# A change to a kernel

A Trainium2 kernel in Tile for eight cores. Each change is traced through the code before it is run; then its result is given, and at the end why.

## The reference

~~~python
import numpy as np
import jax
import jax.numpy as jnp
def _softmax(x, axis=-1):
    return jax.nn.softmax(x, axis=axis)
def _gelu(x):
    return jax.nn.gelu(x, approximate=True)
def _silu(x):
    return jax.nn.silu(x)
def _sigmoid(x):
    return jax.nn.sigmoid(x)
def _layernorm(x, axis=-1, eps=1e-05):
    m = jnp.mean(x, axis=axis, keepdims=True)
    v = jnp.var(x, axis=axis, keepdims=True)
    return (x - m) / jnp.sqrt(v + eps)
def _scatter_add(tgt, idx, src, axis=0):
    return tgt.at[idx].add(src)
def _segment_sum(src, seg, n):
    return jax.ops.segment_sum(src, seg, n)
kernel_name = 'mk_recurrent_d1_jaxref_r4_062429'
def setup_float32(seed: int=0):
    np.random.seed(seed)
    _w = jnp.asarray
    def _L0_attn_setup():
        import jax, jax.numpy as jnp
        import numpy as np
        DIM = 256
        NUM_HEADS = 16
        DIM_HEAD = DIM // NUM_HEADS
        NORM = DIM_HEAD ** (-0.5)
        key = jax.random.key(0)
        k0, k1, k2, k3 = jax.random.split(key, 4)
        B, N = (2, 512)
        x = jax.random.normal(k0, (B, N, DIM), dtype=jnp.float32)
        Wq = jax.random.normal(k1, (NUM_HEADS, DIM_HEAD, DIM_HEAD), dtype=jnp.float32) * DIM_HEAD ** (-0.5)
        Wp = jax.random.normal(k2, (DIM, DIM), dtype=jnp.float32) * DIM ** (-0.5)
        bp = jax.random.normal(k3, (DIM,), dtype=jnp.float32) * 0.01
        return {'x': x, 'Wq': Wq, 'Wp': Wp, 'bp': bp}
    _L0_attn_in = _L0_attn_setup()
    def _L0_ffn_setup():
        import jax, jax.numpy as jnp
        import numpy as np
        import math
        BETA = 0.9
        THRESHOLD = 1.0
        NUM_STEPS = 5
        ALPHA = 2.0
        @jax.custom_vjp
        def spike_fn(u):
            return (u > 0).astype(u.dtype)
        def _spike_fwd(u):
            return (spike_fn(u), u)
        def _spike_bwd(u, g):
            s = jnp.pi / 2.0 * ALPHA * u
            return (g * (ALPHA / 2.0) / (1.0 + s * s),)
        spike_fn.defvjp(_spike_fwd, _spike_bwd)
        key = jax.random.key(0)
        k1, k2, k3 = jax.random.split(key, 3)
        n_embd = 256
        x = jax.random.normal(k1, (4, 512, n_embd), dtype=jnp.float32)
        W_fc = jax.random.normal(k2, (4 * n_embd, n_embd), dtype=jnp.float32) / math.sqrt(n_embd)
        W_proj = jax.random.normal(k3, (n_embd, 4 * n_embd), dtype=jnp.float32) / math.sqrt(4 * n_embd)
        return {'x': x, 'W_fc': W_fc, 'W_proj': W_proj}
    _L0_ffn_in = _L0_ffn_setup()
    _d = {'L0_attn_x': _L0_attn_in['x'], 'L0_attn_Wq': _L0_attn_in['Wq'], 'L0_attn_Wp': _L0_attn_in['Wp'], 'L0_attn_bp': _L0_attn_in['bp'], 'L0_ffn_W_fc': _L0_ffn_in['W_fc'], 'L0_ffn_W_proj': _L0_ffn_in['W_proj']}
    _x0 = _d['L0_attn_x']
    _d['L0_attn_x'] = jax.random.normal(jax.random.fold_in(jax.random.key(0), 1), (16, 1024, 256), dtype=_x0.dtype)
    del _x0
    return _d
def reference_float32(L0_attn_x, L0_attn_Wq, L0_attn_Wp, L0_attn_bp, L0_ffn_W_fc, L0_ffn_W_proj):
    def _L0_attn_ref(x, Wq, Wp, bp):
        import jax, jax.numpy as jnp
        import numpy as np
        DIM = 256
        NUM_HEADS = 16
        DIM_HEAD = DIM // NUM_HEADS
        NORM = DIM_HEAD ** (-0.5)
        B, N, D = x.shape
        xh = x.reshape(B, N, NUM_HEADS, DIM_HEAD)
        q = jnp.einsum('bnhd,hed->bnhe', xh, Wq)
        scores = jnp.einsum('bnhe,bmhe->bhnm', q, q)
        scores = scores / NORM
        attn = jax.nn.softmax(scores, axis=-1)
        res = jnp.einsum('bhnm,bmhe->bnhe', attn, q)
        y = res.reshape(B, N, D)
        y = y @ Wp.T + bp
        return y
    def _L0_ffn_ref(x, W_fc, W_proj):
        import jax, jax.numpy as jnp
        import numpy as np
        import math
        BETA = 0.9
        THRESHOLD = 1.0
        NUM_STEPS = 5
        ALPHA = 2.0
        @jax.custom_vjp
        def spike_fn(u):
            return (u > 0).astype(u.dtype)
        def _spike_fwd(u):
            return (spike_fn(u), u)
        def _spike_bwd(u, g):
            s = jnp.pi / 2.0 * ALPHA * u
            return (g * (ALPHA / 2.0) / (1.0 + s * s),)
        spike_fn.defvjp(_spike_fwd, _spike_bwd)
        h = jnp.square(jax.nn.relu(jnp.einsum('bsd,fd->bsf', x, W_fc)))
        y = jnp.einsum('bsf,df->bsd', h, W_proj)
        def step(mem, _):
            reset = jax.lax.stop_gradient(spike_fn(mem - THRESHOLD))
            mem_new = BETA * mem + y - reset * THRESHOLD
            spk = spike_fn(mem_new - THRESHOLD)
            return (mem_new, spk)
        mem0 = jnp.zeros_like(y)
        _, spks = jax.lax.scan(step, mem0, None, length=NUM_STEPS)
        return jnp.sum(spks, axis=0) / NUM_STEPS
    x = L0_attn_x
    xn = _layernorm(x, axis=-1)
    s = _L0_attn_ref(xn, L0_attn_Wq, L0_attn_Wp, L0_attn_bp)
    g = _silu(_L0_ffn_ref(xn, L0_ffn_W_fc, L0_ffn_W_proj))
    x = x + s * g
    return x
_drawn_inputs = setup_float32
def setup_float32(seed=0):
    import zlib
    import numpy as np
    out = dict(_drawn_inputs(seed))
    spreads = {}
    factors = {'L0_attn_bp': 8.0}
    for name, (base, spread) in spreads.items():
        noise = np.random.default_rng([zlib.crc32(name.encode()), seed]).standard_normal(out[name].shape)
        drawn = base * np.exp(spread * noise) if base else spread * noise
        out[name] = jnp.asarray(drawn.astype(out[name].dtype))
    for name, factor in factors.items():
        out[name] = (out[name] * factor).astype(out[name].dtype)
    return out
def setup_inputs():
    return {k: jnp.asarray(v).astype(jnp.bfloat16) for k, v in setup_float32(0).items()}
def reference(**inputs):
    out = reference_float32(**{k: v.astype(jnp.float32) for k, v in inputs.items()})
    return jax.tree.map(lambda v: v.astype(jnp.bfloat16), out)
~~~

## The kernel

This version passes the check below.

~~~python
import concourse.bass as bass
from concourse import mybir
from concourse.masks import make_identity
A = mybir.ActivationFunctionType
O = mybir.AluOpType
BF = mybir.dt.bfloat16
F32 = mybir.dt.float32
I32 = mybir.dt.int32
AX = mybir.AxisListType
LIMIT = 129.0
CHUNKS = [(0, 0, 512), (0, 512, 512), (1, 0, 512), (1, 512, 256), (1, 768, 128), (1, 896, 128)]
def input_shard_spec():
    return {"L0_attn_x": (("core_a", "core_b", "hbm"), None, None)}
def kernel(tc, ins, outs):
    nc = tc.nc
    x, wq, wp, bp = ins["L0_attn_x"], ins["L0_attn_Wq"], ins["L0_attn_Wp"], ins["L0_attn_bp"]
    wfc, wpj = ins["L0_ffn_W_fc"], ins["L0_ffn_W_proj"]
    out = outs[0]
    PS = bass.MemoryType.PSUM
    with (
        nc.allow_low_precision(reason="bf16 operands of matmuls"),
        tc.tile_pool(name="one", bufs=1) as one,
        tc.tile_pool(name="work", bufs=2) as work,
        tc.tile_pool(name="big", bufs=1) as big,
        tc.tile_pool(name="rp", bufs=3) as rp,
        tc.tile_pool(name="ep", bufs=8) as ep,
        tc.tile_pool(name="ps_s", bufs=2, space=PS) as ps_s,
        tc.tile_pool(name="ps_o", bufs=1, space=PS) as ps_o,
        tc.tile_pool(name="ps_m", bufs=1, space=PS) as ps_m,
    ):
        xs = one.tile([128, 2, 8, 256], BF, name="xs")
        xv = [x[b, :, :].rearrange("(p j) d -> p j d", j=8) for b in range(2)]
        wq_s = one.tile([128, 2, 16], BF, name="wq_s")
        nc.sync.dma_start(out=xs[:, 0, 0:4, :], in_=xv[0][:, 0:4, :])
        nc.scalar.dma_start(out=wq_s[:], in_=wq[:, :, :].rearrange("(a h) e d -> (h e) a d", a=2))
        nc.sync.dma_start(out=xs[:, 0, 4:8, :], in_=xv[0][:, 4:8, :])
        wfc_s = one.tile([128, 8, 256], BF, name="wfc_s")
        wpj_s = one.tile([128, 2, 1024], BF, name="wpj_s")
        wp_s = one.tile([128, 2, 256], BF, name="wp_s")
        bp_s = one.tile([128, 256], BF, name="bp_s")
        def late_loads():
            for t in (xs[:, 1, 0, 0:1], wfc_s[:, 0, 0:1], wpj_s[:, 0, 0:1], wp_s[:, 0, 0:1]):
                nc.gpsimd.tensor_copy(out=t, in_=qt[:, 0, 0, 0:1])
            nc.sync.dma_start(out=xs[:, 1], in_=xv[1])
            nc.sync.dma_start(out=wfc_s[:], in_=wfc[:, :].rearrange("(c p) d -> p c d", p=128))
            nc.sync.dma_start(out=wpj_s[:], in_=wpj[:, :].rearrange("(c p) f -> p c f", p=128))
            nc.sync.dma_start(out=wp_s[:], in_=wp[:, :].rearrange("(c p) d -> p c d", p=128))
            nc.gpsimd.memset(bp_s[:], 0.0)
            nc.sync.dma_start(out=bp_s[0:1, :], in_=bp[:].unsqueeze(0))
        nc.scalar.preload_act_table(A.Sqrt)
        eps = one.tile([128, 1], F32, name="eps")
        nc.gpsimd.memset(eps[:], 1e-5)
        ident = one.tile([128, 128], BF, name="ident")
        make_identity(nc, ident[:])
        bmask = one.tile([128, 8, 16], BF, name="bmask")
        nc.gpsimd.memset(bmask[:], 1.0)
        nc.gpsimd.affine_select(out=bmask[:], in_=bmask[:], compare_op=O.is_ge, fill=0.0,
                                base=0, pattern=[[-16, 8], [0, 16]], channel_multiplier=1)
        nc.gpsimd.affine_select(out=bmask[:], in_=bmask[:], compare_op=O.is_ge, fill=0.0,
                                base=15, pattern=[[16, 8], [0, 16]], channel_multiplier=-1)
        wblk = one.tile([128, 4, 4, 32], BF, name="wblk")
        nc.gpsimd.memset(wblk[:], 0.0)
        sel = one.tile([128, 128], BF, name="sel")
        nc.gpsimd.memset(sel[:], 0.0)
        bias_k = one.tile([128, 1], F32, name="bias_k")
        rowmask = one.tile([128, 1], F32, name="rowmask")
        nc.gpsimd.memset(rowmask[:], 0.0)
        for j in range(4):
            nc.gpsimd.memset(sel[32 * j:32 * j + 32, 32 * j + 16:32 * j + 17], -1.0)
            nc.gpsimd.memset(bias_k[32 * j:32 * j + 32, :], 1.0)
            nc.gpsimd.memset(bias_k[32 * j:32 * j + 16, :], 0.0)
            nc.gpsimd.memset(rowmask[32 * j:32 * j + 16, :], 1.0)
        ones1 = one.tile([128, 128], BF, name="ones1")
        va = one.tile([128, 2, 8, 16, 32], BF, name="va")
        def va_pad(b):
            nc.gpsimd.memset(va[:, b, :, :, 16:32].bitcast(F32), 0.0)
            nc.gpsimd.memset(va[:, b, :, :, 16:17], 1.0)
        def late_constants():
            nc.gpsimd.memset(ones1[:], 0.0)
            nc.gpsimd.memset(ones1[0:1, :], 1.0)
            nc.gpsimd.memset(cneg[:].bitcast(F32), 0.0)
            va_pad(1)
        def soon():
            return tc.high_priority(300)
        def misc(shape, dt):
            return ps_m.tile(shape, dt, name="m", tag="m")
        wexp = one.tile([128, 2, 8, 16], BF, name="wexp")
        wv = one.tile([128, 2, 128], BF, name="wv")
        def build_wq():
            pw = misc([128, 2, 128], BF)
            for a in range(2):
                nc.gpsimd.tensor_tensor(out=wexp[:, a], in0=wq_s[:, a, :].unsqueeze(1).broadcast_to([128, 8, 16]), in1=bmask[:], op=O.mult)
                nc.tensor.transpose(pw[:, a, :], wexp[:, a].rearrange("p h d -> p (h d)"), ident[:])
            nc.scalar.copy(out=wv[:], in_=pw[:])
            for a in range(2):
                nc.gpsimd.tensor_copy(out=wblk[:, 2 * a:2 * a + 2, :, 0:16],
                                      in_=wv[:, a, :].rearrange("p (g h e) -> p g h e", g=2, h=4))
        xnt = one.tile([128, 2, 2, 1024], BF, name="xnt")
        def ln_stats(b, st, js=range(8)):
            if js[0] == 0:
                st["stats"] = work.tile([128, 8, 6], F32, name="stats")
                st["mv"] = work.tile([128, 8, 2], F32, name="mv")
            for j in js:
                nc.vector.bn_stats(out=st["stats"][:, j, :], in_=xs[:, b, j, :])
            for j in js:
                nc.vector.bn_aggr(out=st["mv"][:, j, :], in_=st["stats"][:, j, :])
        def ln_rstd(b, st):
            mv = st["mv"]
            v = work.tile([128, 8], F32, name="v")
            y = work.tile([128, 8], F32, name="rstd")
            nv = work.tile([128, 8], F32, name="nv")
            nmr = work.tile([128, 8], F32, name="nmr")
            ii = work.tile([128, 8], I32, name="ii")
            tt = work.tile([128, 8], F32, name="tt")
            nc.vector.tensor_scalar(out=v[:], in0=mv[:, :, 1], scalar1=1e-5, scalar2=None, op0=O.add)
            nc.vector.tensor_scalar(out=ii[:], in0=v[:].bitcast(I32), scalar1=1, scalar2=None, op0=O.logical_shift_right)
            nc.vector.tensor_scalar(out=y[:].bitcast(I32), in0=ii[:], scalar1=-1.0, scalar2=float(0x5F3759DF), op0=O.mult, op1=O.add)
            nc.vector.tensor_scalar(out=nv[:], in0=v[:], scalar1=-0.5, scalar2=None, op0=O.mult)
            for _ in range(3):
                nc.vector.tensor_tensor(out=tt[:], in0=y[:], in1=y[:], op=O.mult)
                nc.vector.tensor_tensor(out=tt[:], in0=tt[:], in1=nv[:], op=O.mult)
                nc.vector.scalar_tensor_tensor(out=y[:], in0=tt[:], scalar=1.5, in1=y[:], op0=O.add, op1=O.mult)
            nc.vector.scalar_tensor_tensor(out=nmr[:], in0=mv[:, :, 0], scalar=-1.0, in1=y[:], op0=O.mult, op1=O.mult)
            st["rstd"], st["nmr"] = y, nmr
            st["xn"] = big.tile([128, 8, 256], BF, name="xn")
        def ln_rstd_act(st, js):
            if js[0] == 0:
                for n in ("std", "rstd", "nmr"):
                    st[n] = work.tile([128, 8], F32, name=n)
                st["xn"] = big.tile([128, 8, 256], BF, name="xn")
            sl = slice(js[0], js[-1] + 1)
            nc.scalar.activation(st["std"][:, sl], st["mv"][:, sl, 1], A.Sqrt, bias=eps[:])
            nc.vector.reciprocal(out=st["rstd"][:, sl], in_=st["std"][:, sl])
            nc.vector.scalar_tensor_tensor(out=st["nmr"][:, sl], in0=st["mv"][:, sl, 0], scalar=-1.0, in1=st["rstd"][:, sl], op0=O.mult, op1=O.mult)
        def ln_apply(b, st, js, eng):
            for j in js:
                if eng is nc.scalar:
                    nc.scalar.activation(st["xn"][:, j, :], xs[:, b, j, :], A.Identity, scale=st["rstd"][:, j:j + 1], bias=st["nmr"][:, j:j + 1])
                else:
                    eng.tensor_scalar(out=st["xn"][:, j, :], in0=xs[:, b, j, :], scalar1=st["mv"][:, j, 0:1], scalar2=st["rstd"][:, j:j + 1],
                                      op0=O.subtract, op1=O.mult)
        def ln_transpose(b, st, a, ps, eng, js=range(8)):
            for j in js:
                nc.tensor.transpose(ps[:, j, :], st["xn"][:, j, 128 * a:128 * a + 128], ident[:])
            o, i = xnt[:, b, a, 128 * js[0]:128 * js[-1] + 128], ps[:, js[0]:js[-1] + 1, :].rearrange("p j t -> p (j t)")
            if eng is nc.scalar:
                nc.scalar.copy(out=o, in_=i)
            else:
                nc.vector.tensor_copy(out=o, in_=i)
        kt = one.tile([128, 2, 4, 1024], BF, name="kt")
        qt = one.tile([128, 2, 4, 1024], BF, name="qt")
        def proj_k(b, g, c, eng, ps=None):
            cs = slice(512 * c, 512 * c + 512)
            pk = ps if ps is not None else misc([128, 512], F32)[:]
            nc.tensor.matmul(pk, lhsT=wblk[:, g].rearrange("p h e -> p (h e)"), rhs=xnt[:, b, g // 2, cs], start=True, stop=True)
            if eng is nc.scalar:
                nc.scalar.activation(kt[:, b, g, cs], pk, A.Identity, bias=bias_k[:])
            else:
                with soon():
                    nc.vector.tensor_scalar(out=kt[:, b, g, cs], in0=pk, scalar1=bias_k[:], scalar2=None, op0=O.add)
        qmin = one.tile([128, 2, 4, 2], F32, name="qmin")
        sqs = {}
        def square(b, g, c, eng):
            sq = work.tile([128, 512], BF, name="sq")
            cs = slice(512 * c, 512 * c + 512)
            with soon():
                eng.tensor_tensor(out=sq[:], in0=kt[:, b, g, cs], in1=kt[:, b, g, cs], op=O.mult)
            sqs[b, g, c] = sq
        def proj_q(b, g, c, ps=None):
            cs = slice(512 * c, 512 * c + 512)
            pq = ps if ps is not None else misc([128, 512], F32)[:]
            nc.tensor.matmul(pq, lhsT=wblk[:, g].rearrange("p h e -> p (h e)"), rhs=xnt[:, b, g // 2, cs], start=True, stop=False)
            nc.tensor.matmul(pq, lhsT=sel[:], rhs=sqs.pop((b, g, c))[:], start=False, stop=True)
            with soon():
                nc.vector.tensor_scalar(out=qt[:, b, g, cs], in0=pq, scalar1=0.0, scalar2=None, op0=O.add, op1=O.min, accum_out=qmin[:, b, g, c:c + 1])
        flag = one.tile([1, 8], I32, name="flag")
        m128 = one.tile([128, 8], BF, name="m128")
        m1 = one.tile([1, 8], F32, name="m1")
        cmax = one.tile([128, 8, 4, 2], F32, name="cmax")
        cneg = one.tile([128, 8, 128], BF, name="cneg")
        chi = one.tile([128, 8, 4], F32, name="chi")
        checks = []
        def check(b, gs):
            s = len(checks)
            checks.append((b, gs))
            nc.vector.tensor_reduce(out=m128[:, s:s + 1], in_=qmin[:, b, gs[0]:gs[-1] + 1, :], axis=AX.XY, op=O.min)
            pm = misc([1, 128], BF)
            nc.tensor.transpose(pm[:], m128[:, s:s + 1], ident[:])
            with soon():
                nc.vector.tensor_reduce(out=m1[:, s:s + 1], in_=pm[:], axis=AX.X, op=O.min)
            nc.vector.tensor_scalar(out=flag[:, s:s + 1], in0=m1[:, s:s + 1], scalar1=-16.0 - LIMIT, scalar2=None, op0=O.is_lt)
        def true_max(s):
            b, gs = checks[s]
            for g in gs:
                for j in range(8):
                    for h in range(4):
                        for mh in range(2):
                            ps = misc([128, 512], F32)
                            rows = slice(32 * h, 32 * h + 16)
                            nc.tensor.matmul(ps[:], lhsT=qt[rows, b, g, 128 * j:128 * j + 128], rhs=kt[rows, b, g, 512 * mh:512 * mh + 512], start=True, stop=True)
                            nc.vector.tensor_reduce(out=cmax[:, j, h, mh:mh + 1], in_=ps[:], axis=AX.X, op=O.max)
                nc.vector.tensor_reduce(out=chi[:], in_=cmax[:], axis=AX.X, op=O.max)
                cv = cneg[:].rearrange("p j (h e) -> p j h e", e=32)
                nc.vector.tensor_scalar(out=cv[:, :, :, 16], in0=chi[:], scalar1=-1.0, scalar2=None, op0=O.mult)
                nc.vector.scalar_tensor_tensor(out=cv[:, :, :, 17], in0=chi[:], scalar=-1.0, in1=cv[:, :, :, 16], op0=O.mult, op1=O.subtract)
                for j in range(8):
                    pt = misc([128, 128], BF)
                    nc.tensor.transpose(pt[:], cneg[:, j, :], ident[:])
                    qs = qt[:, b, g, 128 * j:128 * j + 128]
                    nc.vector.scalar_tensor_tensor(out=qs, in0=qs, scalar=rowmask[:], in1=pt[:], op0=O.mult, op1=O.add)
        def guard(s):
            fl = flag[0:1, s:s + 1]
            unsafe = nc.values_load(fl, engines=(mybir.EngineType.PE, mybir.EngineType.DVE), min_val=0, max_val=1)
            with tc.If(unsafe, preferred_fallthrough_block=False):
                true_max(s)
        def proj_v(b, a, q, eng, ps=None):
            pv = ps if ps is not None else misc([128, 4, 128], F32)[:]
            for k in range(4):
                j = 4 * q + k
                nc.tensor.matmul(pv[:, k, :], lhsT=xnt[:, b, a, 128 * j:128 * j + 128], rhs=wv[:, a, :], start=True, stop=True)
            o, i = va[:, b, 4 * q:4 * q + 4, 8 * a:8 * a + 8, 0:16], pv.rearrange("p k (h e) -> p k h e", h=8)
            if eng is nc.scalar:
                nc.scalar.copy(out=o, in_=i)
            else:
                with soon():
                    nc.vector.tensor_copy(out=o, in_=i)
        wfct = one.tile([128, 2, 1024], BF, name="wfct")
        wpjt = one.tile([128, 8, 256], BF, name="wpjt")
        wpt = one.tile([128, 2, 256], BF, name="wpt")
        def load_wfc(a):
            pt = misc([128, 8, 128], BF)
            for c in range(8):
                nc.tensor.transpose(pt[:, c, :], wfc_s[:, c, 128 * a:128 * a + 128], ident[:])
            nc.vector.tensor_copy(out=wfct[:, a, :], in_=pt[:].rearrange("p c f -> p (c f)"))
        def load_wpj(a):
            pt = misc([128, 8, 128], BF)
            for c in range(8):
                nc.tensor.transpose(pt[:, c, :], wpj_s[:, a, 128 * c:128 * c + 128], ident[:])
            nc.vector.tensor_copy(out=wpjt[:, :, 128 * a:128 * a + 128], in_=pt[:])
        def load_wp():
            pt = misc([128, 2, 2, 128], BF)
            for a in range(2):
                for c in range(2):
                    nc.tensor.transpose(pt[:, a, c, :], wp_s[:, c, 128 * a:128 * a + 128], ident[:])
            nc.vector.tensor_copy(out=wpt[:], in_=pt[:].rearrange("p a c d -> p a (c d)"))
        gate = one.tile([128, 16, 256], BF, name="gate")
        fst = {}
        def ffn_fc(b, c, f):
            if f == 0:
                fst["h"] = work.tile([128, 8, 512], BF, name="h")
            h = fst["h"]
            ph = misc([128, 512], F32)
            for a in range(2):
                nc.tensor.matmul(ph[:], lhsT=wfct[:, a, 128 * f:128 * f + 128], rhs=xnt[:, b, a, 512 * c:512 * c + 512], start=(a == 0), stop=(a == 1))
            r = rp.tile([128, 512], F32, name="r")
            with soon():
                nc.vector.tensor_scalar(out=r[:], in0=ph[:], scalar1=0.0, scalar2=None, op0=O.max)
            nc.gpsimd.tensor_tensor(out=h[:, f, :], in0=r[:], in1=r[:], op=O.mult)
        def ffn_y(b, c, k, part):
            h = fst["h"]
            if part == 0:
                fst["py"] = misc([128, 2, 256], F32)
            py = fst["py"]
            i = part // 2
            for f in range(4 * (part % 2), 4 * (part % 2) + 4):
                nc.tensor.matmul(py[:, i, :], lhsT=h[:, f, 128 * (2 * k + i):128 * (2 * k + i) + 128], rhs=wpjt[:, f, :], start=(f == 0), stop=(f == 7))
        def ffn_y2(b, c, k):
            py = fst["py"]
            y = work.tile([128, 512], F32, name="y")
            with soon():
                nc.vector.tensor_copy(out=y[:], in_=py[:].rearrange("p a d -> p (a d)"))
            cnt = work.tile([128, 512], BF, name="cnt")
            st = {"y": y, "mem": y, "cnt": cnt}
            vq.append((lif_start, (st,)))
            for _ in range(4):
                for i in range(3):
                    vq.append((lif_step, (st, i)))
            vq.append((lif_gate, (st, b, c, k)))
            blocks.append(st)
        def lif_start(st):
            nc.vector.tensor_scalar(out=st["cnt"][:], in0=st["y"][:], scalar1=1.0, scalar2=None, op0=O.is_gt)
        def lif_step(st, i):
            y, mem, cnt = st["y"], st["mem"], st["cnt"]
            if i == 0:
                st["u"] = work.tile([128, 512], F32, name="u")
                nc.vector.scalar_tensor_tensor(out=st["u"][:], in0=mem[:], scalar=0.9, in1=y[:], op0=O.mult, op1=O.add)
            elif i == 1:
                nxt = work.tile([128, 512], F32, name="mem")
                nc.vector.scalar_tensor_tensor(out=nxt[:], in0=mem[:], scalar=1.0, in1=st["u"][:], op0=O.is_gt, op1=O.subtract, reverse1=True)
                st["mem"] = nxt
            else:
                nc.vector.scalar_tensor_tensor(out=cnt[:], in0=mem[:], scalar=1.0, in1=cnt[:], op0=O.is_gt, op1=O.add)
        def lif_gate(st, b, c, k):
            cnt = st["cnt"]
            th = work.tile([128, 512], BF, name="th")
            nc.scalar.activation(th[:], cnt[:], A.Tanh, scale=0.1)
            t0 = b * 8 + 4 * c + 2 * k
            nc.vector.scalar_tensor_tensor(out=gate[:, t0:t0 + 2, :].rearrange("p a d -> p (a d)"), in0=th[:], scalar=1.0, in1=cnt[:], op0=O.add, op1=O.mult)
            blocks.remove(st)
            gates.add((b, c, k))
        state = {}
        def finish_group(ch, gs):
            w = ch[2]
            po = state.pop("po")
            rn = state["rn"]
            normalise(ch, gs, rn, po)
            if gs[-1] == 3:
                state.pop("rn")
        def normalise(ch, gs, rn, po):
            nt, ng = ch[2] // 128, len(gs)
            pc = po
            if ch != CHUNKS[-1]:
                pc = work.tile([128, nt, 4 * ng, 17], F32, name="pc")
                with soon():
                    nc.vector.tensor_copy(out=pc[:], in_=po[:, :, :, 0:17])
            rc = work.tile([128, nt, 4 * ng], F32, name="rc")
            nc.vector.reciprocal(out=rc[:], in_=pc[:, :, :, 16])
            nc.vector.tensor_tensor(out=rn[:, :, 64 * gs[0]:64 * gs[0] + 64 * ng].rearrange("p n (h e) -> p n h e", e=16), in0=pc[:, :, :, 0:16],
                                    in1=rc[:].unsqueeze(3).broadcast_to([128, nt, 4 * ng, 16]), op=O.mult)
            if gs[-1] == 3:
                ready.append((ch, rn))
        def chunk_ready():
            if not ready:
                return False
            b, t0, w = ready[0][0]
            return all((b, t // 512, (t % 512) // 256) in gates for t in range(t0, t0 + w, 128))
        def chunk_stages(ch, rn):
            b, t0, w = ch
            nt = w // 128
            j0 = t0 // 128
            kk = min(nt, 2)
            st = {}
            out_st = []
            def turn(k):
                if k == 0:
                    st["mine"] = work.tile([128, nt, 256], BF, name="mine")
                pr = misc([128, 2, kk, 128], BF)
                for a in range(2):
                    for n in range(kk):
                        nc.tensor.transpose(pr[:, a, n, :], rn[:, k + n, 128 * a:128 * a + 128], ident[:])
                st["rt"] = rt = work.tile([128, 2, kk * 128], BF, name="rt")
                with soon():
                    nc.vector.tensor_copy(out=rt[:], in_=pr[:].rearrange("p a n t -> p a (n t)"))
            def project(k):
                rt, mine = st["rt"], st["mine"]
                py = ps_s.tile([128, kk, 256], F32, name="py", tag="s") if ch == CHUNKS[-1] else misc([128, kk, 256], F32)
                for n in range(kk):
                    nc.tensor.matmul(py[:, n, :], lhsT=ones1[:], rhs=bp_s[:], start=True, stop=False)
                    for a in range(2):
                        nc.tensor.matmul(py[:, n, :], lhsT=rt[:, a, 128 * n:128 * n + 128], rhs=wpt[:, a, :], start=False, stop=(a == 1))
                sg = work.tile([128, kk, 256], F32, name="sg")
                j = j0 + k
                with soon():
                    nc.vector.scalar_tensor_tensor(out=sg[:], in0=py[:], scalar=0.1, in1=gate[:, b * 8 + j:b * 8 + j + kk, :], op0=O.mult, op1=O.mult)
                nc.vector.tensor_tensor(out=mine[:, k:k + kk, :], in0=sg[:], in1=xs[:, b, j:j + kk, :], op=O.add)
                send(k)
            def send(k):
                mine = st["mine"][:, k:k + kk, :]
                last = ch == CHUNKS[-1]
                every = big.tile([128, 8, kk * 256], BF, name="every", tag="every")
                with tc.collective(replica_groups=[list(range(8))], shared_outs=[every[:]], sems=1) as cc:
                    (recv,) = cc.sems
                    inc = cc.remote_dma_broadcast_einops(every[:], mine.rearrange("p n d -> p (n d)"), remote_sem=recv, repeat="R p f -> S p R f")
                    cc.wait_inc(recv, inc, acquire=[every[:]])
                ov = out[:, :, :].rearrange("(r b) (p j) d -> b p r j d", b=2, j=8)[b]
                for r, eng in ((0, nc.sync), (4, nc.scalar if last else nc.sync)):
                    eng.dma_start(out=ov[:, r:r + 4, j0 + k:j0 + k + kk, :], in_=every[:, r:r + 4, :].rearrange("p r (j d) -> p r j d", d=256))
            for k in range(0, nt, kk):
                out_st += [(turn, (k,)), (project, (k,))]
            return out_st
        units = []
        for ch in CHUNKS:
            nm = 512 // ch[2]
            units += [(ch, g, m, nm, h) for g in range(4) for m in range(0, 8, nm) for h in range(4)]
        tiles, first_tile = [], {}
        while units:
            n = 3
            for u in units[:n]:
                first_tile.setdefault((u[0], u[1]), len(tiles))
            tiles.append(units[:n])
            units = units[n:]
        def scores(i):
            tl = tiles[i]
            st = ps_s.tile([128, 1536], F32, name="st", tag="s")
            with tc.high_priority(400):
                for k in range(max(u[3] for u in tl)):
                    for i, ((b, t0, w), g, m, nm, h) in enumerate(tl):
                        if k < nm:
                            o = 512 * i + w * k
                            nc.tensor.matmul(st[:, o:o + w], lhsT=kt[32 * h:32 * h + 32, b, g, 128 * (m + k):128 * (m + k) + 128],
                                             rhs=qt[32 * h:32 * h + 32, b, g, t0:t0 + w], start=True, stop=True)
            e = ep.tile([128, 1536], BF, name="e")
            n = 512 * len(tl)
            nc.scalar.activation(e[:, :n], st[:, :n], A.Exp, scale=4.0)
            return e
        def pv_matmuls(tl, e):
            for i, (ch, g, m, nm, h) in enumerate(tl):
                b, t0, w = ch
                nt = w // 128
                ng = 4 // nt
                gl = g % ng
                first = m == 0 and h == 0 and gl == 0
                if first:
                    state["po"] = ps_o.tile([128, nt, 4 * ng, 32], F32, name="po", tag="po")
                    if g == 0:
                        state["rn"] = work.tile([128, nt, 256], BF, name="rn")
                po = state["po"]
                for k in range(nm):
                    for n in range(nt):
                        o = 512 * i + w * k + 128 * n
                        nc.tensor.matmul(po[:, n, 4 * gl + h, :], lhsT=e[:, o:o + 128], rhs=va[:, b, m + k, 4 * g + h, :],
                                         start=(first and k == 0 and n == 0), stop=(m + k == 7), skip_group_check=True)
                if m + nm == 8 and h == 3 and gl == ng - 1:
                    finish_group(ch, list(range(g - ng + 1, g + 1)))
        vq, blocks, pq, ready, gates = [], [], [], [], set()
        st0, st1 = {}, {}
        build_wq()
        va_pad(0)
        pt0 = ps_s.tile([128, 8, 128], BF, name="pt0", tag="s")
        ph0 = ps_s.tile([128, 3, 512], F32, name="ph0", tag="s")
        pq1 = ps_o.tile([128, 512], F32, name="pq1", tag="po")
        for c in range(2):
            js = list(range(4 * c, 4 * c + 4))
            ln_stats(0, st0, js)
            ln_rstd_act(st0, js)
            ln_apply(0, st0, js[:3], nc.vector)
            ln_apply(0, st0, js[3:], nc.scalar)
            ln_transpose(0, st0, 0, pt0[:], nc.vector, js)
            proj_k(0, 0, c, nc.scalar, ps=ph0[:, c, :])
            square(0, 0, c, nc.vector)
            proj_q(0, 0, c, ps=ph0[:, 2, :] if c == 0 else pq1[:])
        check(0, [0])
        warm = one.tile([128, 1], F32, name="warm")
        nc.scalar.activation(warm[:], kt[:, 0, 0, 1023:1024], A.Exp, scale=0.0)
        for q in range(2):
            proj_v(0, 0, q, nc.scalar, ps=ph0[:, q, :].rearrange("p (k f) -> p k f", k=4))
        guard(0)
        late_loads()
        late_constants()
        LATE = 10**6
        bg = []
        COST = {proj_k: 1350, proj_v: 1450}
        def put(due, f, *a, cond=None, pre=None, cost=None):
            bg.append((due, cond, pre, f, a, cost or COST.get(f, 1550)))
        c0, c1, c2 = CHUNKS[:3]
        def tile_of(ch, g):
            return first_tile[ch, g]
        def put_kq(b, g, due):
            for c in range(2):
                put(due, proj_k, b, g, c, nc.vector)
            for c in range(2):
                put(due, proj_q, b, g, c, pre=(square, (b, g, c, nc.vector)))
        def put_ffn(b, c, due):
            for f in range(8):
                put(due, ffn_fc, b, c, f)
            for k in range(2):
                for part in range(4):
                    put(due, lambda k=k, part=part: [ffn_y(b, c, k, part), ffn_y2(b, c, k) if part == 3 else None],
                        cond=(lambda: len(blocks) < 2))
        guards = []
        now = {"i": -1, "free": 0}
        def put_check(due, b, gs):
            def f():
                check(b, gs)
                guards.append((min(now["i"] + 3, due), len(checks) - 1))
            put(due - 1, f)
        due = tile_of(c0, 1) - 3
        put_kq(0, 1, due - 1)
        put_check(due, 0, [1])
        due = tile_of(c0, 2) - 3
        put(due - 1, lambda: ln_transpose(0, st0, 1, misc([128, 8, 128], BF)[:], nc.vector))
        put_kq(0, 2, due - 1)
        put_check(due, 0, [2])
        for q in range(2):
            put(due + 1, proj_v, 0, 1, q, nc.vector)
        due = tile_of(c0, 3) - 3
        put_kq(0, 3, due - 1)
        put_check(due, 0, [3])
        for j in range(8):
            vq.append((ln_stats, (1, st1, [j])))
        vq.append((ln_rstd, (1, st1)))
        for js in ([0, 1, 2, 3], [4, 5, 6, 7]):
            vq.append((ln_apply, (1, st1, js, nc.vector)))
        vq.append((lambda: gates.add("ln1"), ()))
        for a in range(2):
            put(LATE, lambda a=a: ln_transpose(1, st1, a, misc([128, 8, 128], BF)[:], nc.vector), cond=lambda: "ln1" in gates)
        for f in (load_wfc, load_wpj):
            for a in range(2):
                put(LATE, f, a)
        put(LATE, load_wp)
        put_ffn(0, 0, LATE)
        due = tile_of(c2, 0) - 3
        for a in range(2):
            for q in range(2):
                put(due - 1, proj_v, 1, a, q, nc.vector)
        for g in range(4):
            put_kq(1, g, due - 1)
            put_check(due, 1, [g])
        put_ffn(0, 1, LATE)
        put_ffn(1, 0, LATE)
        put_ffn(1, 1, LATE)
        def pop_bg():
            f, a, cost = bg.pop(0)[3:]
            f(*a)
            now["free"] = max(now["free"], 1331 * now["i"]) + cost
            if bg and bg[0][2] is not None:
                bg[0][2][0](*bg[0][2][1])
        es = [scores(0), scores(1)]
        for i, tl in enumerate(tiles):
            now["i"] = i
            while guards and guards[0][0] <= i:
                guard(guards.pop(0)[1])
            if i + 2 < len(tiles):
                es.append(scores(i + 2))
            pv_matmuls(tl, es[i])
            if chunk_ready() and not pq:
                pq.extend(chunk_stages(*ready.pop(0)))
            if now["free"] < 1331 * (i + 1):
                if pq:
                    f, a = pq.pop(0)
                    f(*a)
                    now["free"] = max(now["free"], 1331 * i) + 1400
                elif bg and (bg[0][1] is None or bg[0][1]()):
                    pop_bg()
            while any(c[0] <= i + 1 for c in bg):
                pop_bg()
            for _ in range(2 if len(vq) > 14 else 1):
                if vq:
                    f, a = vq.pop(0)
                    f(*a)
        assert not bg and not vq, (len(bg), len(vq))
        while pq or ready:
            if not pq:
                pq.extend(chunk_stages(*ready.pop(0)))
            f, a = pq.pop(0)
            f(*a)
~~~

## The check

Each version is built for the chip and then run in the instruction-level simulator with its race detector on. The run must end, and the outputs must be finite and agree with the reference within bounds. A version can fail by a data race, a semaphore race, a deadlock, NaN or inf, wrong values, a read of memory that it has not written, or a refusal by the build. The simulator fills memory that was never written with NaN and refuses most reads of bytes that still belong to an earlier tile. Tile gives a tile its slot at its first write; tiles of one tag take their slots in the order in which the code first writes them, while other ready work may be reordered; a deadlock over slots is found when the kernel is built. The race detector takes semaphore waits and drains, with what follows from them, as order. Queue order serves between TensorE's matmuls and transposes, except in the row-tile case below; on another engine it does not order a compute instruction's write after an earlier compute instruction's read, whatever the distance. It also counts as data races, when nothing orders them, two engines on one PSUM bank and 32-partition quadrant, reads included; two matmuls from different row tiles of one tiling mode into one bank and quadrant; and two Pool instructions in which different Q7 cores both read or both write the same 16 partitions, the cores being counted from each operand's start partition. A wait on an engine's compute instruction covers its earlier compute instructions. Most reads of SBUF or PSUM bytes last written under another tensor's name are refused, padding included.

## Change 1, to the kernel above

~~~diff
--- before.py
+++ after.py
@@ -7,7 +7,7 @@
 F32 = mybir.dt.float32
 I32 = mybir.dt.int32
 AX = mybir.AxisListType
-LIMIT = 129.0
+LIMIT = 60.0
 CHUNKS = [(0, 0, 512), (0, 512, 512), (1, 0, 512), (1, 512, 256), (1, 768, 128), (1, 896, 128)]
 def input_shard_spec():
     return {"L0_attn_x": (("core_a", "core_b", "hbm"), None, None)}
@@ -78,7 +78,6 @@
         def late_constants():
             nc.gpsimd.memset(ones1[:], 0.0)
             nc.gpsimd.memset(ones1[0:1, :], 1.0)
-            nc.gpsimd.memset(cneg[:].bitcast(F32), 0.0)
             va_pad(1)
         def soon():
             return tc.high_priority(300)
@@ -416,6 +415,7 @@
         st0, st1 = {}, {}
         build_wq()
         va_pad(0)
+        nc.gpsimd.memset(cneg[:].bitcast(F32), 0.0)
         pt0 = ps_s.tile([128, 8, 128], BF, name="pt0", tag="s")
         ph0 = ps_s.tile([128, 3, 512], F32, name="ph0", tag="s")
         pq1 = ps_o.tile([128, 512], F32, name="pq1", tag="po")
~~~

### Trace

1. Hunks, in order.
 - `LIMIT = 60.0`: read only in `check`, as `-16.0 - LIMIT`. The threshold goes from -145 to -76.
 - `late_constants` loses the `cneg` memset. `ones1` and `va_pad(1)` stay.
 - The same memset now follows `va_pad(0)`, before the prologue tiles. Buffer `cneg`: [128, 8, 128] bf16. No shape, tag or pool changes.

2. What does the flag measure? `bias_k` puts 1 in rows 16..31 of each head's 32 rows of `kt`. `sel` sums all 32 squares with weight -1 into row 16. That row of `qt` is therefore -(|q|^2 + 16), and the flag means |q|^2 > 60. The q entries have variance near 1 over 16 dims, with mean |q|^2 near 16. The largest squared singular value of a 16x16 Gaussian/4 matrix is about 3 to 4, which gives a tail scale near 7. Over 32768 vectors per core the maximum lands near 60 to 90. The branch is therefore likely taken in some groups, where 129 probably never took it. Both outcomes must be right.

3. Unflagged path: the exponent is 4(q·k - |q|^2 - 16). The self key gives e^-64, nonzero in fp32 and bf16. For any key, 4(q·k - |q|^2) <= |k|^2 <= 60, so the top is e^-4. No overflow, and the sum is positive. Closed.

4. Taken path: who writes `cneg` before the transpose reads it? `true_max` writes only columns e = 16 and 17 of each 32, while the transpose reads all 128. `guard(0)` is traced before `late_constants()`, so in the old place the zeros would have come after guard 0. Now the memset precedes `check(0, [0])` and `guard(0)`. The name `cneg` is bound where `cmax` and `chi` are, before `build_wq()` runs, so the call finds it. Bitcast: 128 bf16 become 64 F32 per j, all bytes covered.

5. Run `true_max(0)`: b=0, g=0. First trip j=0, h=0, mh=0: rows 0..15, lhsT [16, 128], rhs [16, 512], one bank of tag "m". Middle j=4, h=2, mh=1: rows 64..79, keys 512..1023. Last j=7, h=3, mh=1: rows 96..111. Each writes `cmax[:, j, h, mh]`, so all 64 columns are filled before `chi` reads them. Could two row tiles hit the bank together? "m" has one slot. The next matmul needs the slot released by the DVE reduce, which itself waited on the previous matmul, so they are ordered.

6. The arithmetic: column 16 gets bf16(-c), column 17 gets -c minus that. After the transpose, partition 32h+16 holds the high part and 32h+17 the residual. `qs * rowmask + pt` keeps q in rows 0..15 and replaces row 16, removing the old -(|q|^2 + 16); rows 18..31 become 0. `kt` rows 16 and 17 are 1, so the score is q·k - c with maximum near 0. Rounding of c is common to all keys of a query and cancels in `normalise`.

7. Operands: one PSUM input (`pt`) beside an SBUF one. All 128-partition SBUF inputs start in quadrant 0. `pt` is bf16 with 256 B read and 256 B written. The Trainium skill lets VectorE read any dtype from PSUM. Legal.

8. Is `qt` rewritten before its readers? Group 1's guard runs by i = first tile - 3, before `scores(i+2)` = first - 1 is written. Checks for b=1 are due before `tile_of(c2, 0)` likewise. `guard(0)` precedes `scores(0)`. Both chunks of b=0 use the corrected group. Closed.

9. A second taken guard rewrites `cneg` columns 16 and 17 after PE reads, and `cmax` after DVE reads. These are tracked tiles whose semaphores are generated. Cores may branch differently, yet the collective lies outside the branch and only waits longer.

10. Pool neighbours: the memset starts at partition 0 and covers all 128, as `va_pad(0)` does, so each core writes its own 16 partitions of an otherwise unwritten tile. `late_constants` keeps `ones1` and `va_pad(1)`, which never touched `cneg`.

11. Slots: the If body was built before with the same tiles in the same order. `cneg` is the only tile of its name in pool `one`, so its memset adds no slot wait.

12. Weighing: the riskiest new access is the transpose reading `cneg` in a taken `guard(0)`, closed by the moved memset. The residual risk is a hazard inside the branch that now probably executes. The forecast is a pass.

Verdict before the run: it passes the check (chance of passing: 82 in 100).

### Result

The version passed the check.

## Why change 1 passed

A near version produced NaN or inf:

~~~text
concourse.bass_interp.WorkerFailure: Worker process crashed during simulation: 1 (exit code 1), 2 (exit code 1), 3 (exit code 1), 4 (exit code 1), 5 (exit code 1), 6 (exit code 1), 7 (exit code 1), 8 (exit code 1)
Worker 1 raised bass_rust.NonfiniteError: m_477 has 15360 nan elements, 93.75%
(The other workers' errors are in this exception's `raised`, and on stderr.)
~~~

From that version to this one:

~~~diff
--- before.py
+++ after.py
@@ -79,5 +79,4 @@
             nc.gpsimd.memset(ones1[:], 0.0)
             nc.gpsimd.memset(ones1[0:1, :], 1.0)
-            nc.gpsimd.memset(cneg[:].bitcast(F32), 0.0)
             va_pad(1)
         def soon():
@@ -417,4 +416,5 @@
         build_wq()
         va_pad(0)
+        nc.gpsimd.memset(cneg[:].bitcast(F32), 0.0)
         pt0 = ps_s.tile([128, 8, 128], BF, name="pt0", tag="s")
         ph0 = ps_s.tile([128, 3, 512], F32, name="ph0", tag="s")
~~~

The place most easily broken is the taken arm of `guard(0)`. `true_max` writes only `cv[:, :, :, 16]` and `cv[:, :, :, 17]`, yet `nc.tensor.transpose(pt[:], cneg[:, j, :], ident[:])` reads all 128 columns. The other 120 get their bytes only from `nc.gpsimd.memset(cneg[:].bitcast(F32), 0.0)`. That line now stands after `va_pad(0)`, before `check(0, [0])` and `guard(0)`, so Tile orders the transpose after it.

The near version, with the same limit of 60, kept the memset in `late_constants()`, which is called after `guard(0)`. Its message, "m_477 has 15360 nan elements, 93.75%", fits a [128, 128] tile of tag "m". Of 16384 elements, 8 rows (two per head, four heads) came from written columns, and the remaining 120 × 128 = 15360 are NaN. The message does not name the line, but `guard(0)` is the only guard traced before the late memset, and `pt` in `true_max` is the only [128, 128] tile of tag "m", so a transpose in the taken arm of group 0 is the source.

The rule is the checker's: unwritten memory is NaN. The original kernel carried the same late memset and passed at `LIMIT = 129.0`, presumably because `unsafe` stayed 0 for group 0 there; no printed run shows that flag.

On a chip. No chip run of this version is shown, and a pass in the simulator leaves that open.

The trace in hindsight. Step 4 decided it: the transpose reads 128 columns, `true_max` writes two of each 32, and the moved memset precedes `guard(0)`. Step 2 rested on an estimate of the largest |q|^2. The near version settles it for one group: a transpose of mostly unwritten columns ran, so worker 1 took the arm in group 0 at 60. The pass then answers the doubt left in step 12, that a hazard inside the executed arm might show, for these inputs in the simulator. How the other groups or the other cores branched is not printed.

To carry over: when a threshold change can make a rarely taken arm run, check that every byte the arm reads, beyond the columns it writes itself, is initialised in code traced before that arm's guard.
